# A change to a kernel

A Trainium2 kernel in raw Bass. Each change is traced through the code before it is run; then its result is given, and at the end why.

## The inputs

The reference program's inputs, by name, type and shape:

~~~text
x: float32 [1, 256, 256, 128]
L0_conv_mask: float32 [1, 256, 256]
L0_conv_ln_w: float32 [128]
L0_conv_ln_b: float32 [128]
L0_conv_w_tri: float32 [128, 4]
L0_conv_w_q: float32 [128, 128]
L0_conv_w_k: float32 [128, 128]
L0_conv_w_v: float32 [128, 128]
L0_conv_w_g: float32 [128, 128]
L0_conv_b_g: float32 [128]
L0_conv_w_o: float32 [128, 128]
L0_conv_b_o: float32 [128]
L1_conv_in_proj_w: float32 [512, 128]
L1_conv_conv_w: float32 [256, 1, 3, 3]
L1_conv_conv_b: float32 [256]
L1_conv_x_proj_w: float32 [4, 40, 256]
L1_conv_dt_projs_w: float32 [4, 256, 8]
L1_conv_dt_projs_b: float32 [4, 256]
L1_conv_A_logs: float32 [1024, 16]
L1_conv_Ds: float32 [1024]
L1_conv_ln_w: float32 [256]
L1_conv_ln_b: float32 [256]
L1_conv_out_proj_w: float32 [128, 256]
~~~

## The kernel

This version passes the check below. Parts that the changes do not touch are left out, as marked.

~~~python
from contextlib import ExitStack
import concourse.bass as bass
from concourse import mybir
P = 128
ALU = mybir.AluOpType
ACT = mybir.ActivationFunctionType
F32 = mybir.dt.float32
BF16 = mybir.dt.bfloat16
def wait(eng, sem, value):
    if not (isinstance(value, int) and value <= 0):
        eng.wait_ge(sem, value)
def turns(n, h, more=0):
    return (n - h) * 8 + 16 * more
def layer0(nc, T, N):
    HD, NH = 32, 4
    NT = N // P
# ... lines 17 to 20 left out
    with ExitStack() as ctx:
        def sb(name, shape, dt=F32):
            return ctx.enter_context(nc.sbuf_tensor(name, shape, dt))
# ... lines 24 to 34 left out
        with ExitStack() as c:
            CH, TOK = 2 * N // P, P
            xin = c.enter_context(nc.sbuf_tensor("xin", [P, 2, TOK, P], F32))
            st = c.enter_context(nc.sbuf_tensor("gst", [P, 32, CH, 6], F32))
            mvg = c.enter_context(nc.sbuf_tensor("mvg", [P, 32, 2], F32))
# ... lines 40 to 95 left out
        with ExitStack() as c:
# ... lines 97 to 100 left out
            xh = c.enter_context(nc.sbuf_tensor("xh", [P, BUFS, W2, P], F32))
            bs = c.enter_context(nc.sbuf_tensor("bs", [P, BUFS, W2, 6], F32))
            mv0 = c.enter_context(nc.sbuf_tensor("mv0", [P, BUFS, W2, 2], F32))
            sd = c.enter_context(nc.sbuf_tensor("sd", [P, BUFS, W2], F32))
# ... lines 105 to 110 left out
            pt = c.enter_context(nc.psum_tensor("pt", [P, 2, 512], F32))
# ... lines 112 to 142 left out
            with nc.Block() as block:
# ... lines 144 to 187 left out
                def _(dve):
                    dve.wait_ge(s_w, 32)
                    nc.vector.tensor_scalar(mk[:], mk[:], 1.0, 1e9, ALU.subtract, ALU.mult).then_inc(s_m, 1)
# ... lines 191 to 200 left out
                    def turn(t, h, stages):
                        m = (h - 1) % BUFS
                        if "new" in stages:
# ... lines 204 to 206 left out
                            last.then_inc(s_bn, 1)
# ... lines 208 to 210 left out
                        if "new" in stages:
                            dve.wait_ge(s_bn, t * 2 + 1)
                            nc.vector.memset(held0[:], 0.0)
                            for a in range(W2):
                                last = nc.vector.bn_aggr(mv0[:, h, a], bs[:, h, a])
                            last.then_inc(s_bn, 1)
                        if "mid" in stages:
                            dve.wait_ge(s_rc, t)
                            for a in range(W2):
                                last = nc.vector.tensor_scalar(xh[:, m, a], xh[:, m, a], mv0[:, m, a, 0:1], sd[:, m, a:a + 1],
                                                               ALU.subtract, ALU.mult)
                            last.then_inc(s_ln, 1)
                    pairs(dve, turn)
                @block.scalar
                def _(act):
                    def turn(t, h, stages):
# ... lines 227 to 229 left out
                        if "end" in stages:
                            n, e = t - 2, (h - 2) % BUFS
                            act.wait_ge(s_b, n + 1)
                            wait(act, s_st[e], dmas(n, e))
                            nc.scalar.copy(tr[:, e], pb[:, h % 2]).then_inc(s_tr, 1)
                        if "mid" in stages:
                            n, m = t - 1, (h - 1) % BUFS
                            act.wait_ge(s_t, n + 1)
                            wait(act, s_so[m], dmas(n, m))
# ... lines 239 to 241 left out
                def _(pe):
                    pe.wait_ge(s_w, 32)
                    def turn(t, h, stages):
                        if "end" in stages:
                            pe.wait_ge(s_xo, t - 1)
                            wait(pe, s_tr, t - 3)
                            pe.matmul(pb[:, h % 2], wtri[:], xo[:, (h - 2) % BUFS], start=True, stop=True).then_inc(s_b, 1)
                        if "mid" in stages:
                            m = (h - 1) % BUFS
                            pe.wait_ge(s_ln, t)
                            wait(pe, s_xo, t - 2)
                            for a in range(W2):
                                mm = pe.transpose(pt[:, m % 2, a * P:(a + 1) * P], xh[:, m, a], ident0[:])
                            mm.then_inc(s_t, 1)
                    pairs(pe, turn)
        with ExitStack() as c:
            def sc(name, shape, dt=F32):
                return c.enter_context(nc.sbuf_tensor(name, shape, dt))
            def sem(name):
                return c.enter_context(nc.semaphore(name))
# ... lines 262 to 287 left out
            banks = c.enter_context(nc.psum_tensor("banks", [P, 8, 512], F32))
# ... lines 289 to 321 left out
            with nc.Block() as block:
                @block.sync
                def _(sp):
# ... lines 325 to 329 left out
                    sp.dma_start(bg[:], T["b_g"].partition_broadcast(P)).then_inc(s_w, 16)
# ... lines 331 to 338 left out
                    def turn(r, h, stages):
                        if isinstance(r, int) and r == 0:
                            load_row(0, 0)
                        if "new" in stages and not (isinstance(r, int) and r == N - 1):
                            wait(sp, s_sc, r * NH)
# ... lines 344 to 353 left out
                def _(pe):
                    pe.wait_ge(s_w, 16 * 8)
                    pe.wait_ge(s_ini, 1)
                    def project(r, h):
                        pe.wait_ge(s_xn[h], turns(r, h, 1))
                        wait(pe, s_qe, r)
                        for k in range(2):
                            mm = pe.matmul(ps_qk[:, k * N:(k + 1) * N], wqk[:, k], xn[:, h], start=True, stop=True)
                        mm.then_inc(s_qk, 1)
                        wait(pe, s_ve, r * 2)
                        for a in range(NT):
                            mm = pe.matmul(ps_vg[:, a * 256:(a + 1) * 256], xn[:, h, a * P:(a + 1) * P],
                                           wvg[:].rearrange("p k c -> p (k c)"), start=True, stop=True)
                        mm.then_inc(s_vg, 1)
                    def turned(r, h):
                        for d in range(NH):
                            pe.wait_ge(s_ex, r * NH + (d + 1))
                            for k in range(NT):
                                for a in range(NT):
                                    mm = pe.transpose(banks[:, 2 + d, (k * NT + a) * P:(k * NT + a + 1) * P],
                                                      ss[:, h, d, a, k * P:(k + 1) * P], ident0[:])
                            mm.then_inc(s_tf, 1)
                    def sums(r, h, d):
                        if d == 0:
                            wait(pe, s_gs, r)
                            pe.wait_ge(s_ve, r * 2 + 1)
                        pe.wait_ge(s_ta if d % 2 else s_tv, r * 2 + (d // 2 + 1))
                        for k in range(NT):
                            mm = pe.matmul(ps_o[HD * d:HD * d + HD, 0:N], vv[:, h, k, HD * d:HD * d + HD], pT[:, d, k],
                                           start=(k == 0), stop=(k == NT - 1))
                        if d == NH - 1:
                            mm.then_inc(s_o, 1)
                    def scores(r, h, d):
# ... lines 387 to 389 left out
                        wait(pe, s_ta if d % 2 else s_tv, r * 2 + (d // 2 - 1))
                        for a in range(NT):
# ... lines 392 to 394 left out
                            mm = pe.matmul(dst, ones3[HD * d:HD * d + 3], mrow[HD * d:HD * d + 3, h], start=False, stop=True)
                        mm.then_inc(s_sc, 1)
                    def turn_factors(r):
                        pe.wait_ge(s_dn, r * 2 + 2)
                        wait(pe, s_xe, r - 1)
                        for a in range(NT):
                            mm = pe.transpose(ps_x[:, a * P:(a + 1) * P], den[:, a].rearrange("p h d -> p (h d)"), ident0[:])
                        mm.then_inc(s_gt, 1)
                    def output(r, h):
                        pe.wait_ge(s_gs, r + 1)
                        pe.wait_ge(s_xr[h], turns(r, h, 1))
                        pe.wait_ge(s_fc, min(r + 2, N) if isinstance(r, int) else r + 2)
                        wait(pe, s_xe, r)
                        for a in range(NT):
                            dst = ps_x[:, N + a * P:N + (a + 1) * P]
                            pe.matmul(dst, wo0[:], goT[:, h, a * P:(a + 1) * P], start=True, stop=False)
                            mm = pe.matmul(dst, xr[:, h, a], ident0[:], start=False, stop=True)
                        mm.then_inc(s_xf, 1)
# ... lines 413 to 432 left out
                def _(act):
                    def turn(r, h, stages):
                        if "new" in stages:
                            act.wait_ge(s_qk, r + 1)
                            wait(act, s_sc, r * NH - NH)
# ... lines 438 to 441 left out
                        if "mid" in stages:
                            for d in (1, 3):
                                act.wait_ge(s_tf, r * NH + (d + 1 - NH))
                                wait(act, s_o, r - 1)
                                nc.scalar.copy(pT[:, d].rearrange("p k n -> p (k n)"), banks[:, 2 + d]).then_inc(s_ta, 1)
                        for d in range(NH):
                            if "mid" in stages and d == 1:
                                act.wait_ge(s_gt, r)
                                wait(act, s_gs, r - 1)
                                nc.scalar.copy(fT[:], ps_x[:, 0:N]).then_inc(s_fc, 1)
                            if "new" in stages:
                                act.wait_ge(s_nm, r * NH + (d + 1))
                                for a in range(NT):
                                    last = nc.scalar.activation(ss[:, h, d, a], ss[:, h, d, a], ACT.Exp, bias=nmx[:, h, d, a:a + 1],
                                                                accum_out=se[:, h, a, d:d + 1])
                                last.then_inc(s_ex, 1)
                        if "end" in stages:
                            act.wait_ge(s_xf, r - 1)
                            wait(act, s_out[h], turns(r - 2, h))
                            wait(act, s_bn, r - 3)
# ... lines 462 to 466 left out
                def _(dve):
# ... lines 468 to 470 left out
                    def factors(r, h):
                        dve.wait_ge(s_ex, r * NH + NH)
                        dve.wait_ge(s_ge, r + 1)
                        wait(dve, s_gt, r)
                        nc.vector.scalar_tensor_tensor(out=den[:].rearrange("p a h d -> p (a h) d"),
                                                       in0=ge[:, h].rearrange("p a (h d) -> p (a h) d", h=NH), scalar=1.0,
                                                       in1=se[:, h].rearrange("p a h -> p (a h)").unsqueeze(2).to_broadcast([P, NT * NH, HD]),
                                                       op0=ALU.add, op1=ALU.mult).then_inc(s_dn, 1)
                        dve.wait_ge(s_dn, r * 2 + 1)
                        nc.vector.reciprocal(den[:], den[:]).then_inc(s_dn, 1)
                    def gated(r, h):
                        dve.wait_ge(s_o, r + 1)
                        dve.wait_ge(s_fc, r + 1)
                        wait(dve, s_xf, r - 1)
                        nc.vector.tensor_tensor(goT[:, h], ps_o[:, 0:N], fT[:], ALU.mult).then_inc(s_gs, 1)
                    def turn(r, h, stages):
                        if "new" in stages:
# ... lines 488 to 490 left out
                            nc.vector.tensor_tensor(ge[:, h], vg[:, :, 1], bg[:].unsqueeze(1).to_broadcast([P, NT, P]), ALU.add).then_inc(s_ve, 1)
                        if "mid" in stages:
                            for d in (0, 2):
                                dve.wait_ge(s_tf, r * NH + (d + 1 - NH))
                                wait(dve, s_o, r - 1)
                                nc.vector.tensor_copy(pT[:, d].rearrange("p k n -> p (k n)"), banks[:, 2 + d]).then_inc(s_tv, 1)
                            factors(r - 1, 1 - h)
                        if "new" in stages:
                            for d in range(NH):
                                dve.wait_ge(s_sc, r * NH + (d + 1))
                                nc.vector.memset(held1[:, NH * h + d:NH * h + d + 1], 0.0)
                                for a in range(NT):
                                    last = nc.vector.tensor_tensor_reduce(ss[:, h, d, a], banks[:, 2 + d, a * N:(a + 1) * N], tri[:, a, d],
                                                                          1.0, -3.0e38, ALU.add, ALU.max, mx[:, h, d, a:a + 1])
                                last.then_inc(s_sm, 1)
# ... lines 506 to 515 left out
                    def minus(r, h, d):
                        dve.wait_ge(s_sm, r * NH + (d + 1))
                        nc.vector.tensor_scalar(nmx[:, h, d], mx[:, h, d], -1.0, None, ALU.mult).then_inc(s_nm, 1)
# ... lines 519 to 526 left out
                    nc.vector.tensor_tensor(dv[:], dv[:], dv[:], ALU.mult).then_inc(s_f, 1)
# ... lines 528 to 532 left out
        with ExitStack() as c:
# ... lines 534 to 549 left out
            with nc.Block() as block:
                @block.sync
                def _(sp):
# ... lines 553 to 555 left out
                    def step(k, h):
                        wait(sp, s_n, k - 1)
# ... lines 558 to 569 left out
                def _(dve):
# ... lines 571 to 573 left out
                    def step(k, h):
                        dve.wait_ge(s_x[h], turns(k, h, 1))
                        wait(dve, s_o[h], turns(k, h))
                        nc.vector.tensor_scalar(xb[:, h, :, 1:N + 1], xa[:, h], gm[:], gs[:], ALU.subtract, ALU.mult).then_inc(s_n, 1)
                    chunks(dve, step)
def layer1(nc, T, H, W):
    NB_ROW = W // 32
    NB = (H // 16) * NB_ROW
    KS = (0, 2, 1, 3)
# ... lines 583 to 588 stand in the diff
        def sem(name):
            return ctx.enter_context(nc.semaphore(name))
        dA = ctx.enter_context(nc.psum_tensor("dA", [P, 2, 2, 512], F32))
        yps = ctx.enter_context(nc.psum_tensor("yps", [P, 4, 256], F32))
        cps = ctx.enter_context(nc.psum_tensor("cps", [P, 512], F32))
        misc = ctx.enter_context(nc.psum_tensor("misc", [P, 512], F32))
# ... lines 595 to 597 left out
        selc = sb("selc", [96, NST, P], BF16)
# ... lines 599 to 605 left out
        aneg = sb("aneg", [P, 4, 2, NST])
# ... lines 607 to 616 left out
        xs = sb("xs", [P, 2, 2, 512])
        xdbl = sb("xdbl", [104, 2, 512])
        part = sb("part", [96, 2, 512], BF16)
# ... lines 620 to 634 stand in the diff
        rstd = sb("rstd", [P, 4])
        held = sb("held", [P, 1])
        g = sb("g", [P, 2, 512])
# ... lines 638 to 654 stand in the diff
            s_ld2 = c2.enter_context(nc.semaphore("s_ld2"))
            s_zero = c2.enter_context(nc.semaphore("s_zero1"))
            s_v = c2.enter_context(nc.semaphore("s_v1"))
# ... lines 658 to 661 left out
            with nc.Block() as block:
                @block.sync
                def _(sp):
                    loads = [
# ... lines 666 to 678 left out
                        (selF, T["selc"]),
# ... lines 680 to 688 left out
                @block.vector
                def _(dve):
                    nc.vector.memset(dpw, 0.0).then_inc(s_zero, 1)
# ... lines 692 to 698 stand in the diff
                    for f in range(2):
                        for t in range(9):
                            last = nc.vector.tensor_scalar(tmpw[:, f * 9 + t], win[:, f], cw[:, f, t:t + 1], None, ALU.mult)
                    last.then_inc(s_scaled, 1)
                    nc.vector.tensor_copy(selc[:], selF)
# ... lines 704 to 708 left out
                    nc.vector.tensor_scalar(nident[:], ident[0:96, 0:96], -1.0, None, ALU.mult)
                    dve.wait_ge(s_v, 4)
                    for f in range(2):
                        nc.vector.tensor_scalar(dsd[:, f], ident[:], dsum[:, f:f + 1], None, ALU.mult)
# ... lines 713 to 745 left out
                def _(pe):
# ... lines 747 to 750 left out
                    srcs = [tmpw[:, t] for t in range(18)] + [win[:, 2], win[:, 3]]
                    srcs += [xpw[:, k, f * P:(f + 1) * P] for k in range(4) for f in range(2)]
# ... lines 753 to 758 left out
                        pe.transpose(misc[0:cols, 0:rows], src, ident[0:rows, 0:rows]).then_inc(s_tp, 1)
                        n += 1
        s_dec = sem("s_dec")
# ... lines 762 to 767 stand in the diff
        s_bst = sem("s_bst")
        s_bld = sem("s_bld")
        s_soft = sem("s_soft")
        s_dt = sem("s_dt")
        s_dtu = sem("s_dtu")
        s_mf = sem("s_mf")
        s_me = sem("s_me")
        s_xg = sem("s_xg")
# ... lines 776 to 787 left out
        JOBS = {}
        for q in range(4):
            kind = "pre" if q == 3 else "own"
# ... lines 791 to 794 left out
            JOBS[DT1[q]] = (kind, "dt", (q + 1) % 4, 1)
        for q, u in enumerate((5, 6)):
            JOBS[u] = ("post", "unpermute", q)
        for q, u in enumerate((12, 13)):
            JOBS[u] = ("post", "turn_back", q)
        JOBS[OUT_AT] = ("post", "out", 0)
        for f, u in enumerate((21, 22)):
            JOBS[u] = ("own", "gate", f)
        TAPS = ((0, 2, 4, 6, 8, 9), (0, 1, 3, 5, 7, 8, 9))
        for f, u in enumerate((24, 29)):
            for t in range(len(TAPS[f]) - 1):
                JOBS[u + t] = ("pre", "conv", f, t)
        for q, u in enumerate((41, 42)):
# ... lines 808 to 814 stand in the diff
            return [JOBS[u] for u in sorted(JOBS) if JOBS[u][0] in kinds and fills(JOBS[u])]
        PRE = order(("pre",))
        FIRST, FULL = order(("pre", "own")), order(("pre", "own", "post"))
        LAST = order(("own", "post"))
        POST = order(("post",))
        class Phase:
            def __init__(self, kinds, jobs, b, before):
                self.kinds, self.jobs, self.b, self.before = kinds, jobs, b, before
            def misc(self, job):
                return self.before + self.jobs.index(job) + 1
            def has(self, job):
                return job is not None and job[0] in self.kinds
# ... lines 827 to 836 left out
        PRO = Phase(("pre",), PRE, -1, 0)
# ... lines 838 to 842 left out
        def row0(b):
            return b // NB_ROW * 8 if not isinstance(b, int) else (b // NB_ROW) * 8
        def col0(b):
            return b % NB_ROW * 32
        with nc.Block() as block:
            @block.sync
            def _(sp):
                def load_xg(b):
                    for s in range(2):
                        for q in range(2):
                            sp.dma_start(xg[:, s, 5 * q:5 * q + 5, :],
                                         xgp[:, bass.ds(row0(b) + (s * (H // 2) + 5 * q), 5), bass.ds(col0(b), 34)]).then_inc(s_xg, 16)
# ... lines 855 to 870 stand in the diff
                            dst = outd[0, bass.ds(row0(b) + s * (H // 2), 8), bass.ds(col0(b) + 8 * w, 8), :]
# ... lines 872 to 893 stand in the diff
                store(NB - 1)
                sp.wait_ge(s_ot, 16 * 8 * NB + 16)
            @block.tensor
            def _(pe):
                def job(ph, j, b):
                    kind, what = j[0], j[1]
                    if what == "conv" and j[3] > 0:
                        pass
                    else:
                        n = ph.misc(j if fills(j) else ("pre", "conv", j[2], len(TAPS[j[2]]) - 2)) - 1
                        if not (isinstance(n, int) and n == 0):
                            pe.wait_ge(s_me, n)
                    if what == "conv":
                        f, slot = j[2], j[3]
                        if f == 0 and slot == 0:
                            pe.wait_ge(s_xg, b * 64 + 64)
                        for t in range(TAPS[f][slot], TAPS[f][slot + 1]):
                            dy, dx = t // 3, t % 3
                            mm = pe.matmul(misc[:, :], wconv[:, f, t], xg[:, :, dy:dy + 8, dx:dx + 32],
                                           start=(t == 0), stop=(t == 8))
                        if t == 8:
                            mm.then_inc(s_mf, 1)
                    elif what == "to_pixels":
                        q = j[2]
                        pe.wait_ge(s_silu, b + 1)
                        for p in range(2):
                            for f in range(2):
                                mm = pe.transpose(misc[:, (2 * p + f) * P:(2 * p + f + 1) * P], xc[:, f, 2 * q + p], ident[:])
                        mm.then_inc(s_mf, 1)
                    elif what == "permute":
                        p = j[2]
                        for f in range(2):
                            mm = pe.matmul(misc[:, f * 256:f * 256 + 256], xcT[:, p, f * P:(f + 1) * P], pfwd[:], start=True, stop=True)
                        mm.then_inc(s_mf, 1)
                    elif what == "xproj":
                        step = j[2]
                        for f in range(2):
                            mm = pe.matmul(misc[0:104, :], wx[:, KS[step], f], xs[:, KS[step] % 2, f],
                                           start=(f == 0), stop=(f == 1))
                        mm.then_inc(s_mf, 1)
                    elif what == "dt":
                        step, f = j[2], j[3]
                        pe.matmul(misc[:, :], wdt[:, KS[step], f], xdbl[:, step % 2], start=True, stop=True).then_inc(s_mf, 1)
# ... lines 937 to 941 left out
                    elif what == "unpermute":
                        q = j[2]
                        pe.wait_ge(s_yout, b * 4 + 4)
                        for p in range(2):
                            for o in range(2):
                                mm = pe.matmul(misc[:, p * 256:p * 256 + 256], pbwd[:, o], yT[:, 2 * q + p, o * 256:o * 256 + 256],
                                               start=(o == 0), stop=(o == 1))
                        mm.then_inc(s_mf, 1)
                    elif what == "turn_back":
# ... lines 951 to 953 left out
                        for f in range(2):
                            for p in range(2):
                                mm = pe.transpose(misc[:, (2 * f + p) * P:(2 * f + p + 1) * P], yp[:, 2 * q + p, f * P:(f + 1) * P], ident[:])
                        mm.then_inc(s_mf, 1)
                    elif what == "out":
                        pe.wait_ge(s_g, b + 1)
                        pe.wait_ge(s_x1w, b + 1)
                        for p in range(4):
# ... lines 962 to 964 left out
                            mm = pe.matmul(dst, x1w[:, p * P:(p + 1) * P], ident[:], start=False, stop=True)
                        mm.then_inc(s_mf, 1)
                def spread_c(ph, u):
                    step = u // NST
                    if u % NST == 0:
                        pe.wait_ge(s_me, ph.misc(("own" if step else "pre", "split", step, 2)))
                    pe.matmul(cps[:, :], selc[:, u % NST], part[:, u // NST % 2], start=True, stop=True).then_inc(s_cb, 1)
                for u in pre_slots:
                    job(PRO, JOBS[u], 0)
                spread_c(PRO, 0)
                def body(ph):
# ... lines 976 to 992 stand in the diff
                        if u in DS_AT:
                            p = DS_AT.index(u)
                            for f in range(2):
                                pe.matmul(yps[:, p, f * P:(f + 1) * P], xs[:, 0, f, p * P:(p + 1) * P], dsd[:, f],
                                          start=False, stop=False, skip_group_check=True)
                        j = JOBS.get(u)
                        if ph.has(j):
                            job(ph, j, {"pre": b + 1, "own": b, "post": b - 1}[j[0]])
                n = phases(pe, body)
                for u in post_slots:
                    job(Phase(("post",), POST, NB, n), JOBS[u], NB - 1)
            @block.scalar
            def _(act):
                def take(ph, j, b):
# ... lines 1007 to 1014 left out
                    elif what == "gate":
                        wait(act, s_g, b)
                        nc.scalar.copy(sz[:, j[2]].rearrange("p w (r x) -> p r w x", x=8),
                                       misc[:].rearrange("p (r w x) -> p r w x", w=4, x=8)).then_inc(s_me, 1)
                    elif what == "permute":
                        p = j[2]
                        wait(act, s_dtu, b * 4)
                        nc.scalar.copy(xs[:, :, :, p * P:(p + 1) * P].rearrange("p o f l -> p f o l"),
                                       misc[:].rearrange("p (f o l) -> p f o l", f=2, o=2)).then_inc(s_me, 1)
                    elif what == "xproj":
# ... lines 1025 to 1031 stand in the diff
                            last = nc.scalar.copy(part[r:r + 32, j[2] % 2], misc[r:r + 32, :])
                        last.then_inc(s_me, 1)
                    elif what == "dt":
# ... lines 1035 to 1037 left out
                        wait(act, s_dt, n)
                        if f == 0:
                            wait(act, s_dtu, n - 1)
# ... lines 1041 to 1052 left out
                def silus(ph, conv, gate):
                    nc.scalar.preload_act_table(ACT.Silu)
                    act.wait_ge(s_me, ph.misc(("pre", "conv", 1, len(TAPS[1]) - 2) if conv else ("own", "gate", 1)))
                    if gate:
                        last = nc.scalar.activation(sz[:], sz[:], ACT.Silu)
                    if conv:
                        last = nc.scalar.activation(xc[:], xc[:], ACT.Silu)
                    last.then_inc(s_silu, 1)
# ... lines 1061 to 1070 left out
                    nc.scalar.activation(rstd[:], rstd[:], ACT.Exp, scale=-0.5).then_inc(s_rs, 1)
                def decay(v, b):
                    step, st = v // NST, v % NST
# ... lines 1074 to 1083 stand in the diff
                        last = nc.scalar.activation(out[:, f, :, lo:hi],
                                                    dtv[:, step % 2, f].rearrange("p (s l) -> p s l", l=P)[:, :, lo:hi],
                                                    ACT.Exp, scale=aneg[:, KS[step], f, st:st + 1])
                    last.then_inc(s_dec, 1)
# ... lines 1088 to 1091 left out
                def order_out(o, b):
                    act.wait_ge(s_y, b * UN + 32 * (o + 1))
                    for h in range(2):
                        nc.scalar.copy(yT[:, 2 * h:2 * h + 2, 256 * o:256 * o + 256],
                                       yps[:, 2 * h:2 * h + 2]).then_inc(s_yout, 1)
                nc.scalar.preload_act_table_set(TABLES)
                for u in pre_slots:
# ... lines 1099 to 1124 stand in the diff
                end = Phase(("post",), POST, NB, n)
                order_out(1, NB - 1)
                for u in post_slots:
                    take(end, JOBS[u], NB - 1)
                    if JOBS[u] == ("post", "unpermute", 1):
# ... lines 1130 to 1132 left out
            def _(dve):
# ... lines 1134 to 1139 left out
                        dve.wait_ge(s_ot, b * 128 + 16)
                        nc.vector.tensor_copy(outt[:], misc[:].rearrange("p (w c) -> p w c", w=4)).then_inc(s_me, 1)
                def scan(v, b):
# ... lines 1143 to 1158 stand in the diff
                    n = b * 4 + step
                    dve.wait_ge(s_soft, n * 2 + 2)
                    nc.vector.tensor_tensor(dtv[:, step % 2], vab[:], dtv[:, step % 2], ALU.add).then_inc(s_dt, 1)
                def ln_stats(ph, b):
                    dve.wait_ge(s_me, ph.misc(("post", "unpermute", 1)))
                    for p in range(4):
                        last = nc.vector.bn_stats(bst[:, p], yp[:, p])
                    last.then_inc(s_stat, 1)
                    dve.wait_ge(s_stat, b * 2 + 1)
                    nc.vector.memset(held[:], 0.0)
                    for p in range(4):
                        last = nc.vector.bn_aggr(mv[:, p], bst[:, p])
                    last.then_inc(s_stat, 1)
                def ln_apply(b):
                    dve.wait_ge(s_rs, b * 2 + 2)
                    for p in range(4):
                        last = nc.vector.tensor_scalar(yp[:, p], yp[:, p], mv[:, p, 0:1], rstd[:, p:p + 1],
                                                       ALU.subtract, ALU.mult)
                    last.then_inc(s_ln, 1)
                for u in pre_slots:
                    take(PRO, JOBS[u], 0)
                dt_of(0, 0)
                scan(0, 0)
                def body(ph):
                    b = ph.b
                    last = "pre" not in ph.kinds
                    for u in range(UN):
                        if u + 1 < UN:
# ... lines 1187 to 1193 stand in the diff
                        for q in range(4):
                            if u == DT_AT[q] and not (q == 3 and last):
                                dt_of((q + 1) % 4, b + 1 if q == 3 else b)
                        if "post" in ph.kinds and u == LN_AT:
                            ln_stats(ph, b - 1)
                        if "post" in ph.kinds and u == LN_AT + 2:
                            ln_apply(b - 1)
                n = phases(dve, body)
                end = Phase(("post",), POST, NB, n)
                ln_stats(end, NB - 1)
                ln_apply(NB - 1)
# ... lines 1205 to 1220 stand in the diff
                def gated(ph, b):
                    pool.wait_ge(s_me, ph.misc(("post", "turn_back", 1)))
                    nc.gpsimd.tensor_tensor(g[:], g[:], sz[:].rearrange("p f w c -> p f (w c)"), ALU.mult).then_inc(s_g, 1)
# ... lines 1224 to 1226 left out
                def body(ph):
                    b = ph.b
                    last = "pre" not in ph.kinds
                    for u in range(UN):
                        if u + 3 < UN:
# ... lines 1232 to 1237 stand in the diff
                                continue
                            if u == DTU_AT[q]:
                                dtu_of(*at)
                        if u == GATED_AT and "post" in ph.kinds:
                            gated(ph, b - 1)
                n = phases(pool, body)
                gated(Phase(("post",), POST, NB, n), NB - 1)
# ... lines 1245 to 1280 left out
def kernel(**inputs):
# ... lines 1282 to 1291 left out
    N = inputs["x"].shape[1]
# ... lines 1293 to 1295 left out
~~~

## The check

Each version is built for the chip and then run in the instruction-level simulator with its race detector on. The run must end, and the outputs must be finite and agree with the reference within bounds. A version can fail by a data race, a semaphore race, a deadlock, NaN or inf, wrong values, a read of memory that it has not written, or a refusal by the build. The simulator fills memory that was never written with NaN and refuses most reads of bytes that still belong to an earlier tile.

## Change 1, to the kernel above

~~~diff
--- before.py
+++ after.py
@@ -583,6 +583,17 @@
     TABLES = "natural_log_exp_and_others"
     NST = 16
     UN = 4 * NST
+    HB = 4
+    ON_POOL = (2, 6, 10, 14)
+    NP_U, ND_U = 4 * len(ON_POOL), UN - 4 * len(ON_POOL)
+    def on_pool(v):
+        return v % NST in ON_POOL
+    def pool_turn(v):
+        return sum(on_pool(w) for w in range(v))
+    def dve_turn(v):
+        return v - pool_turn(v)
+    def next_dve(v):
+        return v + 1 if not on_pool(v + 1) else v + 2
     with ExitStack() as ctx:
         def sb(name, shape, dt=F32):
             return ctx.enter_context(nc.sbuf_tensor(name, shape, dt))
@@ -620,15 +631,13 @@
         vab = sb("vab", [P, 2, 512])
         dtv = sb("dtv", [P, 2, 2, 512])
         dtu = sb("dtu", [P, 2, 2, 512])
-        bb = sb("bb", [P, 2, NST, 512])
+        bb = sb("bb", [P, 4, 4, 512])
+        cc = sb("cc", [P, 2, len(ON_POOL), 512])
         dbu = sb("dbu", [P, 4, 2, 512])
-        dA2 = sb("dA2", [P, 2, 2, 512])
         hst = sb("hst", [P, 4, 1024])
-        hc = sb("hc", [P, 2, 1024])
+        hc = sb("hc", [P, HB, 1024])
         sz = sb("sz", [P, 2, 4, P])
         yT = sb("yT", [P, 4, 512])
-        def dec(v):
-            return dA[:, v % 4] if v % 4 < 2 else dA2[:, v % 4 - 2]
         yp = xcT
         bst = sb("bst", [P, 4, 6])
         mv = sb("mv", [P, 4, 2])
@@ -638,17 +647,18 @@
         x1 = sb("x1", [P, 2, 8, 32])
         x1w = sb("x1w", [P, 512])
         outt = sb("outt", [P, 4, P])
-        bscr = nc.dram_tensor("l1_bscr", [2, NST, 512], F32, kind="Internal").ap()
+        bscr = nc.dram_tensor("l1_bscr", [2, 2 * NST, 512], F32, kind="Internal").ap()
         with ExitStack() as c2:
             def sb2(name, shape, dt=F32):
                 return c2.enter_context(nc.sbuf_tensor(name, shape, dt))
             win = xs.rearrange("p a b c -> p (a b c)")[:, 0:512].rearrange("p (t c) -> p t c", t=4)
             cw = sb2("cw", [P, 2, 9])
-            tmpw = bb[:, 0].rearrange("p a b -> p (a b)")[:, 0:18 * P].rearrange("p (t c) -> p t c", c=P)
-            xpw = bb[0:40, 1].rearrange("p a b -> p (a b)")[:, 0:1024].rearrange("p (k d) -> p k d", k=4)
+            bbf = bb.rearrange("p q a b -> p (q a b)")
+            tmpw = bbf[:, 0:18 * P].rearrange("p (t c) -> p t c", c=P)
+            xpw = bbf[0:40, 18 * P:18 * P + 1024].rearrange("p (k d) -> p k d", k=4)
             dpw = dbu.rearrange("p a b c -> p (a b c)")[:, 0:8 * 104].rearrange("p (k f r) -> p k f r", k=4, f=2)
             opw = hst.rearrange("p a b -> p (a b)")[:, 0:256]
-            selF = bb[0:96, 1].rearrange("p a b -> p (a b)")[:, 1024:1024 + NST * P].rearrange("p (k d) -> p k d", k=NST)
+            selF = bbf[0:96, 18 * P + 1024:18 * P + 1024 + NST * P].rearrange("p (k d) -> p k d", k=NST)
             dsr = sb2("dsr", [P, 4, 2])
             a4 = sb2("a4", [P, 4, 2, NST])
             s_ld = c2.enter_context(nc.semaphore("s_ld1"))
@@ -692,7 +702,6 @@
                     nc.vector.memset(wx[:], 0.0).then_inc(s_v, 1)
                     nc.vector.memset(zeros[:], 0.0)
                     nc.vector.memset(dA[:], 0.0)
-                    nc.vector.memset(dA2[:], 0.0)
                     nc.vector.memset(epsc[:], 1e-5)
                     dve.wait_ge(s_ld, 16 * 14)
                     dve.wait_ge(s_v, 1)
@@ -762,6 +771,8 @@
         s_inp = sem("s_inp")
         s_scan = sem("s_scan")
         s_hc = sem("s_hc")
+        s_hcp = sem("s_hcp")
+        s_cld = sem("s_cld")
         s_cb = sem("s_cb")
         s_y = sem("s_y")
         s_yout = sem("s_yout")
@@ -808,7 +819,7 @@
             JOBS[u] = ("pre", "to_pixels", q)
         for p, u in enumerate((43, 44, 45, 46)):
             JOBS[u] = ("pre", "permute", p)
-        DS_AT, LN_AT, GATED_AT, SILU_AT = (7, 8, 9, 10), 8, 15, 35
+        DS_AT, LN_AT, GATED_AT, SILU_AT = (7, 8, 9, 10), 8, 15, 37
         def fills(job):
             return not (job[1] == "conv" and job[3] < len(TAPS[job[2]]) - 2)
         def order(kinds):
@@ -855,16 +866,22 @@
                 def load_x1(b):
                     for s in range(2):
                         sp.dma_start(x1[:, s], x1d[:, bass.ds(row0(b) + s * (H // 2), 8), bass.ds(col0(b), 32)]).then_inc(s_x1, 16)
-                def send_b(ph, step, b):
+                def write_b(ph, step, b):
                     n = b * 4 + step
                     sp.wait_ge(s_me, ph.misc(("own" if step else "pre", "xproj", step)))
                     if not (isinstance(n, int) and n < 2):
-                        sp.wait_ge(s_bld, 16 * n - 16)
-                    sp.dma_start(bscr[step % 2], xdbl[16:32, step % 2, :]).then_inc(s_bst, 16)
+                        sp.wait_ge(s_bld, 64 * n - 64)
+                        sp.wait_ge(s_cld, 16 * n - 16)
+                    sp.dma_start(bscr[step % 2], xdbl[0:32, step % 2, :]).then_inc(s_bst, 16)
                     sp.wait_ge(s_bst, n * 16 + 16)
                     if not (isinstance(n, int) and n < 2):
-                        sp.wait_ge(s_inp, n * 16 - 16)
-                    sp.dma_start(bb[:, step % 2], bscr[step % 2].partition_broadcast(P)).then_inc(s_bld, 16)
+                        sp.wait_ge(s_hcp, len(ON_POOL) * n - len(ON_POOL))
+                    sp.dma_start(cc[:, step % 2], bscr[step % 2, ON_POOL[0]:NST:ON_POOL[1] - ON_POOL[0]].partition_broadcast(P)).then_inc(s_cld, 16)
+                def load_b(q, b):
+                    step = q // 4
+                    if not (isinstance(b, int) and b * UN + 4 * q < 16):
+                        sp.wait_ge(s_inp, b * UN + (4 * q - 12))
+                    sp.dma_start(bb[:, q % 4], bscr[step % 2, NST + 4 * (q % 4):NST + 4 * (q % 4) + 4].partition_broadcast(P)).then_inc(s_bld, 16)
                 def store(b):
                     for s in range(2):
                         for w in range(4):
@@ -872,22 +889,33 @@
                             sp.dma_start(dst, outt[64 * s:64 * s + 64, w, :]).then_inc(s_ot, 16)
                 sp.sem_inc(s_ot, 16)
                 load_xg(0)
-                send_b(PRO, 0, 0)
+                write_b(PRO, 0, 0)
+                for q in range(4):
+                    load_b(q, 0)
                 def body(ph):
                     b = ph.b
                     if "post" in ph.kinds:
                         load_x1(b - 1)
-                    send_b(ph, 1, b)
-                    send_b(ph, 2, b)
+                    write_b(ph, 1, b)
+                    for q in range(4, 8):
+                        load_b(q, b)
+                    write_b(ph, 2, b)
+                    load_b(8, b)
                     if "pre" in ph.kinds:
                         sp.wait_ge(s_mf, ph.misc(("own", "gate", 1)))
                         load_xg(b + 1)
                     if "post" in ph.kinds:
                         sp.wait_ge(s_me, ph.misc(("post", "out", 0)))
                         store(b - 1)
-                    send_b(ph, 3, b)
+                    for q in range(9, 12):
+                        load_b(q, b)
+                    write_b(ph, 3, b)
+                    for q in range(12, 16):
+                        load_b(q, b)
                     if "pre" in ph.kinds:
-                        send_b(ph, 0, b + 1)
+                        write_b(ph, 0, b + 1)
+                        for q in range(4):
+                            load_b(q, b + 1)
                 phases(sp, body)
                 load_x1(NB - 1)
                 sp.wait_ge(s_me, len(PRE) + len(FIRST) + (NB - 2) * len(FULL) + len(LAST) + len(POST))
@@ -976,17 +1004,20 @@
                     b = ph.b
                     last = "pre" not in ph.kinds
                     for u in range(UN):
-                        pe.wait_ge(s_hc, b * UN + (u + 1))
-                        if u + 1 < UN:
-                            spread_c(ph, u + 1)
-                        elif not last:
-                            spread_c(ph, 0)
+                        if on_pool(u):
+                            pe.wait_ge(s_hcp, b * NP_U + (pool_turn(u) + 1))
+                        else:
+                            pe.wait_ge(s_hc, b * ND_U + (dve_turn(u) + 1))
+                            if next_dve(u) < UN:
+                                spread_c(ph, next_dve(u))
+                            elif not last:
+                                spread_c(ph, 0)
                         first = u % 32 == 0
                         for p in range(4):
                             if first and p % 2 == 0 and (u or not (isinstance(b, int) and b == 0)):
                                 pe.wait_ge(s_yout, b * 4 + (2 if u else 0) - 1 + p // 2)
                             for f in range(2):
-                                mm = pe.matmul(yps[:, p, f * P:(f + 1) * P], hc[:, u % 2, f * 512 + p * P:f * 512 + (p + 1) * P],
+                                mm = pe.matmul(yps[:, p, f * P:(f + 1) * P], hc[:, u % HB, f * 512 + p * P:f * 512 + (p + 1) * P],
                                                ident[:], is_transpose=True, start=first and p % 2 == 0 and f == 0,
                                                stop=(u % 32 == 31), skip_group_check=True)
                         mm.then_inc(s_y, 1)
@@ -1025,7 +1056,7 @@
                         n = b * 4 + j[2]
                         wait(act, s_bst, n * 16 - 16)
                         nc.scalar.copy(xdbl[:, j[2] % 2], misc[0:104, :])
-                        wait(act, s_cb, n * NST - NST)
+                        wait(act, s_cb, n * (NST - len(ON_POOL)) - (NST - len(ON_POOL)))
                         nc.scalar.copy(part[:, j[2] % 2], misc[0:96, :]).then_inc(s_me, 1)
                     elif what == "split":
                         for r in range(32 * j[3], 96, 32):
@@ -1074,10 +1105,10 @@
                     back = KS[step] >= 2
                     if st == 0:
                         act.wait_ge(s_dt, b * 4 + step + 1)
-                    wait(act, s_scan, b * UN + (v - 3))
-                    out = dec(v).rearrange("p f (s l) -> p f s l", l=P)
+                    wait(act, s_scan, b * UN + (v - 1))
+                    out = dA[:, v % 2].rearrange("p f (s l) -> p f s l", l=P)
                     lo, hi = (0, P - 1) if back else (1, P)
-                    if st < 4:
+                    if st < 2:
                         at = P - 1 if back else 0
                         nc.scalar.copy(out[:, :, :, at], zeros[:].rearrange("p (f s) -> p f s", f=2))
                     for f in range(2):
@@ -1099,26 +1130,26 @@
                     take(PRO, JOBS[u], 0)
                     if JOBS[u] == ("pre", "conv", 1, len(TAPS[1]) - 2):
                         silus(PRO, True, False)
-                for v in range(4):
+                for v in range(2):
                     decay(v, 0)
                 def body(ph):
                     b = ph.b
                     last = "pre" not in ph.kinds
                     for u in range(UN):
+                        if u + 2 < UN:
+                            decay(u + 2, b)
+                        elif not last:
+                            decay(u + 2 - UN, b + 1)
                         if u == 0 and "post" in ph.kinds:
                             order_out(1, b - 1)
                         if u == 32:
                             order_out(0, b)
-                        if u + 4 < UN:
-                            decay(u + 4, b)
-                        elif not last:
-                            decay(u + 4 - UN, b + 1)
-                        j = JOBS.get(u)
+                        j = JOBS.get(u - 2)
                         if ph.has(j):
                             take(ph, j, {"pre": b + 1, "own": b, "post": b - 1}[j[0]])
                         if u == SILU_AT:
                             silus(ph, not last, True)
-                        if u == LN_AT + 1 and "post" in ph.kinds:
+                        if u == LN_AT + 2 and "post" in ph.kinds:
                             rstd_of(b - 1)
                             residual(b - 1)
                 n = phases(act, body)
@@ -1143,16 +1174,19 @@
                     step = v // NST
                     dve.wait_ge(s_dec, b * UN + (v + 1))
                     dve.wait_ge(s_inp, b * UN + (v + 1))
-                    wait(dve, s_hc, b * UN + (v - 3))
+                    if on_pool(v):
+                        wait(dve, s_hcp, b * NP_U + (pool_turn(v) + 1 - len(ON_POOL) // 4))
+                    else:
+                        wait(dve, s_hc, b * ND_U + (dve_turn(v) + 1 - 3))
                     way = slice(None, None, -1) if KS[step] >= 2 else slice(None)
-                    nc.vector.tensor_tensor_scan(hst[:, v % 4, way], dec(v).rearrange("p f c -> p (f c)")[:, way],
+                    nc.vector.tensor_tensor_scan(hst[:, v % 4, way], dA[:, v % 2].rearrange("p f c -> p (f c)")[:, way],
                                                  dbu[:, v % 4].rearrange("p f c -> p (f c)")[:, way],
                                                  0.0, ALU.mult, ALU.add).then_inc(s_scan, 1)
                 def times_c(v, b):
                     dve.wait_ge(s_scan, b * UN + (v + 1))
-                    dve.wait_ge(s_cb, b * UN + (v + 1))
-                    wait(dve, s_y, b * UN + (v - 1))
-                    nc.vector.tensor_tensor(hc[:, v % 2].rearrange("p (f c) -> p f c", f=2),
+                    dve.wait_ge(s_cb, b * ND_U + (dve_turn(v) + 1))
+                    wait(dve, s_y, b * UN + (v + 1 - HB))
+                    nc.vector.tensor_tensor(hc[:, v % HB].rearrange("p (f c) -> p f c", f=2),
                                             hst[:, v % 4].rearrange("p (f c) -> p f c", f=2),
                                             cps[:].unsqueeze(1).to_broadcast([P, 2, 512]), ALU.mult).then_inc(s_hc, 1)
                 def dt_of(step, b):
@@ -1187,7 +1221,8 @@
                             scan(u + 1, b)
                         elif not last:
                             scan(0, b + 1)
-                        times_c(u, b)
+                        if not on_pool(u):
+                            times_c(u, b)
                         j = JOBS.get(u - 2 if u == OUT_AT + 2 else u - 1)
                         if ph.has(j) and u != OUT_AT + 1:
                             take(ph, j, {"pre": b + 1, "own": b, "post": b - 1}[j[0]])
@@ -1205,16 +1240,24 @@
                 take(end, ("post", "out", 0), NB - 1)
             @block.gpsimd
             def _(pool):
-                def pool_wait(sem, value):
-                    pool.wait_ge(sem, value)
                 def inputs(v, b):
                     step, st = v // NST, v % NST
                     if st == 0:
                         pool.wait_ge(s_dtu, b * 4 + step + 1)
-                        pool.wait_ge(s_bld, b * 64 + (16 * step + 16))
+                    if v % 4 == 0:
+                        pool.wait_ge(s_bld, b * 256 + (4 * v + 16))
                     wait(pool, s_scan, b * UN + (v - 3))
                     nc.gpsimd.tensor_tensor(dbu[:, v % 4], dtu[:, step % 2],
-                                            bb[:, step % 2, st].unsqueeze(1).to_broadcast([P, 2, 512]), ALU.mult).then_inc(s_inp, 1)
+                                            bb[:, v // 4 % 4, v % 4].unsqueeze(1).to_broadcast([P, 2, 512]), ALU.mult).then_inc(s_inp, 1)
+                def times_c(v, b):
+                    step, st = v // NST, v % NST
+                    pool.wait_ge(s_scan, b * UN + (v + 1))
+                    if st == ON_POOL[0]:
+                        pool.wait_ge(s_cld, b * 64 + (16 * step + 16))
+                    wait(pool, s_y, b * UN + (v + 1 - HB))
+                    nc.gpsimd.tensor_tensor(hc[:, v % HB].rearrange("p (f c) -> p f c", f=2),
+                                            hst[:, v % 4].rearrange("p (f c) -> p f c", f=2),
+                                            cc[:, step % 2, ON_POOL.index(st)].unsqueeze(1).to_broadcast([P, 2, 512]), ALU.mult).then_inc(s_hcp, 1)
                 def dtu_of(step, b):
                     pool.wait_ge(s_dt, b * 4 + (step + 1))
                     nc.gpsimd.tensor_tensor(dtu[:, step % 2], dtv[:, step % 2], xs[:, KS[step] % 2], ALU.mult).then_inc(s_dtu, 1)
@@ -1232,6 +1275,8 @@
                             inputs(u + 3, b)
                         elif not last:
                             inputs(u + 3 - UN, b + 1)
+                        if on_pool(u):
+                            times_c(u, b)
                         for q in range(4):
                             at = ((q + 1) % 4, b + 1 if q == 3 else b)
                             if q == 3 and last:
~~~

### Trace

1. The hunks, in order.
 - Helpers: `HB = 4`, `ON_POOL = (2, 6, 10, 14)`, `NP_U` = 16, `ND_U` = 48, `pool_turn`, `dve_turn`, `next_dve`.
 - Buffers: `bb` becomes [P,4,4,512], `cc` is new, `hc` gets 4 slots, `dA2` and `dec` go, `bscr` has 32 rows.
 - Setup views move to `bbf`; one memset goes.
 - Semaphores: `s_hcp`, `s_cld`. `SILU_AT` moves 35 to 37.
 - SP: `send_b` splits into `write_b` (s_bst, s_cld) and `load_b` (s_bld, four per step).
 - PE: waits on s_hcp or s_hc, `spread_c` only for DVE turns, `hc[:, u % HB]`.
 - ACT: s_cb count of 12 per step, `decay` two ahead in two dA slots, jobs at `u - 2`, LN one turn later.
 - DVE: `scan` and `times_c` waits. Pool: s_bld wait every four turns, a new `times_c`.

2. Space and setup views. Per partition, `bb` falls from 65536 to 32768 bytes, `cc` adds 16384, `hc` adds 8192 and `dA2` removes 8192, so SBUF shrinks by 16384. PSUM stays dA 4 banks, yps 2, cps 1, misc 1. In `bbf` (8192 elements), tmpw takes 0..2304, xpw 2304..3328 and selF 3328..5376. They are disjoint and fit.

3. Do turn counts hold? Turns 2, 6, 10 and 14 all have v % 4 == 2, so Pool owns hst slot 2 and hc slot 2.
 - scan(6): `pool_turn(6)` = 1, wait 1+1-1 = 1, which is times_c(2) done.
 - scan(4): `dve_turn(4)` = 3, wait 1, which is times_c(0). scan(7): `dve_turn` = 5, wait 3, and turns 0, 1, 3 are the first three.
 - scan(0) of block 1 waits 48-2 = 46. `dve_turn(60)` = 45, so turn 60 is done. The hst reuse closes.

4. hc and s_y. times_c(v) waits s_y at v+1-4 = v-3, so transpose v-4 is done. PE increments s_y once each turn in order on either path. It closes for both writers.

5. cps and s_cb. PE at u=1 issues `spread_c(3)`, u=2 issues none, u=3 issues 4. times_c(3) waits `dve_turn(3)+1` = 3, and the spreads so far are 0, 1, 3. At u=63 `next_dve` is 64, giving `spread_c(ph, 0)`. The overwritten cps value was consumed, since PE first waits s_hc for turn u. The part slot wait is 12(n-1), covering steps through n-2. This closes.

6. Pool operands: hst, cc and hc are SBUF, so the PSUM ban in the Trainium skill is respected. DVE scan reads dA from PSUM and dbu from SBUF, one PSUM tensor input.

7. dA with two slots. decay(v) waits s_scan ≥ v-1, which is scan v-2 done, the last reader of slot v%2. `st < 2` writes the boundary zeros in both slots at each step. ACT writing slot 0 and DVE reading slot 1 are on different banks. Closed.

8. Does the ACT shift deadlock? Before, decay(v) was followed by job v-4; after, decay(u+2) is followed by job u-2, again v-4. The sequence is kept, apart from slots 62 and 63, which are no longer reached. The slot positions DT1 and some others are left out; step 0's dt of the next block must precede decay(0), issued at u=62, so no printed job needs those slots.
 PE blocked at slot U+1 on ACT's job U: ACT needs scan(U+2), at the head of DVE turn U+1, needing decay(U+2) from ACT turn U and inputs(U+2) from Pool turn U-1. Neither needs the blocked PE job.
 At u=32, order_out needs s_y 32 and scan 32, both available before the PE wait for s_yout. LN: DVE ln_stats at 8 needs job 6, taken at ACT turn 8 after scan 8. ACT turn 10 then needs scan 10, issued at DVE turn 9. No cycle.

9. B and C rows. `xdbl[0:32]` goes to bscr[0:32]; B stays at rows 16..31 through `NST + 4*(q%4)`. cc takes rows 2, 6, 10, 14, in `ON_POOL.index` order. That rows 0..15 hold C rests on left-out lines; 40 projected rows and B at 16..31 fit it.

10. cc reuse. At n=2, s_hcp ≥ 4, so step 0's four Pool turns are done. s_cld ≥ 16(n-1) guards bscr; load n-1 may be outstanding too, but the Pool's wait at the first `ON_POOL` turn of step n-2 and later turns lead to xproj of n. No finding is needed from it.

11. s_bld. At the start SP runs `write_b(PRO, 0, 0)` and then
 `for q in range(4): load_b(q, 0)`
 For q=0..3, b=0 the test `b * UN + 4 * q < 16` skips the s_inp wait. Four DMAs are issued one after another, each `.then_inc(s_bld, 16)`, into bb[:,0] to bb[:,3]. Nothing is waited between them.
 Pool at v=0 does `pool.wait_ge(s_bld, b * 256 + (4 * v + 16))`, that is ≥ 16, then reads bb[:,0,0].
 Question: does 16 mean that load 0 landed? The Trainium skill on DMA states that a DMA's 16 increments come from engines that finish independently, and warns that with two in flight on one semaphore a wait for 16·(k+1) can pass before DMA k has landed, the later DMA's increments filling the count. Issue order on the SP queue does not give completion order.
 So with loads 0 and 1 each partly done, 8+8 meets the wait while half of bb[:,0] may be unwritten.

12. Is there another wait that closes it? Pool's other waits before inputs(0) are s_dtu ≥ 1 and s_scan at a value below zero. s_dtu comes from Pool, following s_dt from DVE; neither depends on bb loads. Nothing orders load 0 before load 1.
 Middle trip: load_b(8) waits s_inp ≥ 20, so load 4 is finished, while loads 5, 6 and 7 can be in flight together. Pool at v=20 waits 96 = 16·6, which 6 and 7 can help to meet.
 Last: loads 12..15 behave alike. `write_b` at n=2 waits s_bld ≥ 64 with loads 4..7 issued.

13. How the previous version stood: one load per step, and the next load came only after `send_b`'s `bscr` store, issued on the same queue behind the former load, had reached its full `s_bst` count. The old 16-per-step count therefore had one load in flight at its wait. The change removes that separation. Elsewhere `s_x[h]` and `s_xn[h]` are kept per slot, while `s_xg` is waited at its full 64.

14. Weighing. Slots, turn counts, PSUM and deadlock questions close. The s_bld wait at Pool turn 0 can be met by increments of four different outstanding DMAs, from the first block on. The unordered read of bb is the same fault's data side, but the wait is met first, so the forecast is a semaphore race on s_bld. The doubt left is whether the simulator treats DMAs on one queue as completing in order.

Verdict before the run: it fails with a semaphore race (chance of passing: 23 in 100).

### Result

The version failed with a semaphore race.

~~~text
SemaphoreRace: Pool (I-9328) waits for semaphore $190 s_bld >= 16, which can be met by SP (I-3259) (incremented it to 16) and also by SP (I-3262) (incremented it to 64): on hardware the wait may pass after either.
~~~

## Trying a fix

Step 11 found it: SP I-3259 is load 0 (s_bld to 16), I-3262 load 3 (to 64), and Pool I-9328 waits at turn 0. Each bb quarter needs its own semaphore. `s_cld` is divided by cc slot too.

~~~diff
--- before.py
+++ after.py
@@ -773,10 +773,10 @@
         s_hc = sem("s_hc")
         s_hcp = sem("s_hcp")
-        s_cld = sem("s_cld")
+        s_cld = [sem("s_cld%d" % k) for k in range(2)]
         s_cb = sem("s_cb")
         s_y = sem("s_y")
         s_yout = sem("s_yout")
         s_bst = sem("s_bst")
-        s_bld = sem("s_bld")
+        s_bld = [sem("s_bld%d" % k) for k in range(4)]
         s_soft = sem("s_soft")
         s_dt = sem("s_dt")
@@ -871,16 +871,17 @@
                     sp.wait_ge(s_me, ph.misc(("own" if step else "pre", "xproj", step)))
                     if not (isinstance(n, int) and n < 2):
-                        sp.wait_ge(s_bld, 64 * n - 64)
-                        sp.wait_ge(s_cld, 16 * n - 16)
+                        for k in range(4):
+                            sp.wait_ge(s_bld[k], 16 * n - 16)
+                        sp.wait_ge(s_cld[step % 2], b * 32 + 16 * (step // 2))
                     sp.dma_start(bscr[step % 2], xdbl[0:32, step % 2, :]).then_inc(s_bst, 16)
                     sp.wait_ge(s_bst, n * 16 + 16)
                     if not (isinstance(n, int) and n < 2):
                         sp.wait_ge(s_hcp, len(ON_POOL) * n - len(ON_POOL))
-                    sp.dma_start(cc[:, step % 2], bscr[step % 2, ON_POOL[0]:NST:ON_POOL[1] - ON_POOL[0]].partition_broadcast(P)).then_inc(s_cld, 16)
+                    sp.dma_start(cc[:, step % 2], bscr[step % 2, ON_POOL[0]:NST:ON_POOL[1] - ON_POOL[0]].partition_broadcast(P)).then_inc(s_cld[step % 2], 16)
                 def load_b(q, b):
                     step = q // 4
                     if not (isinstance(b, int) and b * UN + 4 * q < 16):
                         sp.wait_ge(s_inp, b * UN + (4 * q - 12))
-                    sp.dma_start(bb[:, q % 4], bscr[step % 2, NST + 4 * (q % 4):NST + 4 * (q % 4) + 4].partition_broadcast(P)).then_inc(s_bld, 16)
+                    sp.dma_start(bb[:, q % 4], bscr[step % 2, NST + 4 * (q % 4):NST + 4 * (q % 4) + 4].partition_broadcast(P)).then_inc(s_bld[q % 4], 16)
                 def store(b):
                     for s in range(2):
@@ -1246,5 +1247,5 @@
                         pool.wait_ge(s_dtu, b * 4 + step + 1)
                     if v % 4 == 0:
-                        pool.wait_ge(s_bld, b * 256 + (4 * v + 16))
+                        pool.wait_ge(s_bld[v // 4 % 4], b * 64 + (16 * step + 16))
                     wait(pool, s_scan, b * UN + (v - 3))
                     nc.gpsimd.tensor_tensor(dbu[:, v % 4], dtu[:, step % 2],
@@ -1254,5 +1255,5 @@
                     pool.wait_ge(s_scan, b * UN + (v + 1))
                     if st == ON_POOL[0]:
-                        pool.wait_ge(s_cld, b * 64 + (16 * step + 16))
+                        pool.wait_ge(s_cld[step % 2], b * 32 + (16 * (step // 2) + 16))
                     wait(pool, s_y, b * UN + (v + 1 - HB))
                     nc.gpsimd.tensor_tensor(hc[:, v % HB].rearrange("p (f c) -> p f c", f=2),
~~~

A quarter's next load follows s_inp for its four old turns, hence the Pool's wait on the old load; cc's next load likewise follows s_hcp. So each semaphore has one load open. Counts: 16 per step for a quarter, 16 per two steps for cc; write_b still covers n-2. Four more semaphores should fit. The risks are left-out lines naming s_bld and a second fault among the many new waits, which the first one hid. Chance of passing: 82 in 100.

The patched version passed the check.

The pass confirms that one semaphore per `bb` quarter clears the reported race; the patched version was not run on a chip. This cures the fault: each wait now covers the load it was meant for. It adds no order beyond that, and costs four more semaphores. `s_bst` and `s_xg` need no such mend. SP waits for `s_bst` at its full issued count before it goes on, so ACT's lower wait on `s_bst` cannot be met by a later store in place of an earlier one; `s_xg` is waited at its full issued count.

## Why change 1 failed

The rule is in the Trainium skill's DMA page: engines finish independently, so a shared semaphore can pass before the earlier DMA lands. That page reports stale partitions on trn2 in one test program, so a chip could read stale data here too.

In the kernel before the change, `send_b(ph, 1, b)` waited for xproj, which ACT takes after a `decay` that waits on a scan, hence after Pool's first wait.

The trace in hindsight. The forecast was right; step 11 decided it.

Step 12 is false here. "so load 4 is finished" does not follow from `s_inp` ≥ 20: that count rests on Pool's `s_bld` wait for 80 at v = 16, which loads 5, 6 and 7, possibly already issued, can help meet.

Step 9 guessed the C rows.

The result settles step 14's doubt: for these four loads, with no wait between them, one queue gives no completion order. Step 10 left open whether two `cc` loads can overlap on `s_cld`. The message named only `s_bld`, and the patched version divides `s_cld` as well.

To carry over. When one load is split into several DMAs that keep a single semaphore, list which of them can be in flight at each wait. A wait that leaves some of their increments uncounted identifies none of them, unless those increments are ordered after the wait or after the increments that it counts. Waits that follow from an unsafe one inherit the doubt.
